# A change to a kernel

A Trainium2 kernel in raw Bass. Each change is traced through the code before it is run; then its result is given, and at the end why.

## The inputs

The reference program's inputs, by name, type and shape:

~~~text
L0_attn_hidden_states: float32 [4, 512, 512]
L0_attn_wq: float32 [512, 512]
L0_attn_bq: float32 [512]
L0_attn_wk: float32 [512, 512]
L0_attn_bk: float32 [512]
L0_attn_wv: float32 [512, 512]
L0_attn_bv: float32 [512]
L0_attn_wl: float32 [512, 512]
L0_attn_bl: float32 [512]
L0_ffn_w1: float32 [1376, 512]
L0_ffn_w2: float32 [1376, 512]
L0_ffn_w3: float32 [512, 1376]
~~~

## The kernel

This version passes the check below. Parts that the changes do not touch are left out, as marked.

~~~python
from contextlib import ExitStack
import numpy as np
import concourse.bass as bass
from concourse import mybir
F32 = mybir.dt.float32
F32R = mybir.dt.float32r
BF16 = mybir.dt.bfloat16
ALU = mybir.AluOpType
ACT = mybir.ActivationFunctionType
AX = mybir.AxisListType
P = 128
NF4 = np.array([-1.0, -0.6961928009986877, -0.5250730514526367, -0.39491748809814453,
# ... lines 13 to 16 left out
BOUNDS = (NF4[:-1] + NF4[1:]) * np.float32(0.5)
LEVELS = len(BOUNDS)
QBLOCK = 64
EPS = 1e-5
TINY = 1.2e-38
STEEP = float(2.0 ** 64)
def level_bound(i):
    b = BOUNDS[i]
    return float(b if NF4[i + 1] > 0 else np.nextafter(b, np.float32(2.0), dtype=np.float32))
def layer_kernel(nc, x, wq, bq, wk, bk, wv, bv, w1, w2, w3, out):
    B, S, E = x.shape
    T = B * S
    KC = E // P
    H, D = 32, 16
    HID = w1.shape[0]
    NJ = -(-HID // P)
    HLAST = HID - (NJ - 1) * P
    TB = 256
    NB = T // TB
    NT = TB // P
    Q4 = 4
    TI = TB // Q4
    GI = 16
# ... lines 40 to 43 left out
    JA = 5
    J_OF = [range(JA), range(JA, NJ)]
    BLOCKS_A = JA * P * E // (P * QBLOCK)
    BLOCKS_B = (HID - JA * P) * E // (P * QBLOCK)
    BLOCKS_3 = HID * E // (P * QBLOCK)
    NA, N_B, N3 = (-(-b // NB) for b in (BLOCKS_A, BLOCKS_B, BLOCKS_3))
    NJH = max(len(js) for js in J_OF)
    QN = 2 * NA + N3
    FA, FB, F3 = NA * QBLOCK, N_B * QBLOCK, N3 * QBLOCK
    CHAINS = [(0, 2 * FA), (2 * FA, 2 * FA + F3)]
# ... lines 54 to 61 stand in the diff
    qk_d = nc.dram_tensor("qk_parts", [2, 3, E, T], BF16, kind="Internal").ap()
    v_d = nc.dram_tensor("v_feature_major", [E, T], F32, kind="Internal").ap()
    xT_d = nc.dram_tensor("x_feature_major", [E, T], F32, kind="Internal").ap()
    ctx_d = nc.dram_tensor("context_feature_major", [E, T], F32, kind="Internal").ap()
    x1_d = nc.dram_tensor("x1_feature_major", [E, T], F32, kind="Internal").ap()
    dq_d = nc.dram_tensor("dequantised", [3, HID * E], F32, kind="Internal").ap()
    def features(t, t0, n=TB):
        return t.rearrange("(c p) t -> p c t", p=P)[:, :, bass.ds(t0, n)]
    with ExitStack() as both, ExitStack() as first:
        def sb(name, shape, dt, stack=first):
            return stack.enter_context(nc.sbuf_tensor(name, shape, dt))
        def sem(name):
            return both.enter_context(nc.semaphore(name))
        def bank(name, n):
# ... lines 76 to 81 stand in the diff
        def in_part(lo, hi):
            return part[:, lo:hi].rearrange("p a e -> p (a e)")
        ctx = in_part(0, 4)[0:Q4 * D].rearrange("p (h i) -> p h i", h=H)
        y1 = in_part(4, 6).rearrange("p (c t) -> p c t", c=KC)
        ctxT = in_part(6, 8).rearrange("p (c t) -> p c t", c=KC)
# ... lines 87 to 97 stand in the diff
        x_h = sb("x_h", [P, KC, TB], F32R)
        x_l = sb("x_l", [P, KC, TB], F32R)
        qk = sb("qk", [P, 2, KC, TB], F32)
# ... lines 101 to 110 left out
        nf_raw = sb("nf_raw", [P, QN * QBLOCK], F32)
        nf_w = sb("nf_w", [P, QN * QBLOCK], F32)
        nf_acc = sb("nf_acc", [P, QN * QBLOCK], F32)
        nf_y = sb("nf_y", [P, NY, FY], F32)
# ... lines 115 to 120 left out
        second = both
        f1_h = sb("f1_h", [P, 2, KC, NJ * P], F32R, second)
        f1_l = sb("f1_l", [P, 2, KC, NJ * P], F32R, second)
        f3_h = sb("f3_h", [P, NJ, E], F32R, second)
        f3_l = sb("f3_l", [P, NJ, E], F32R, second)
        NS = 5
        stg = sb("stg", [P, NS + 1, KC, P], F32, second)
        x1 = sb("x1", [P, KC, TB], F32, second)
        x1_h = sb("x1_h", [P, KC, TB], F32R, second)
        x1_l = sb("x1_l", [P, KC, TB], F32R, second)
        silu = sb("silu", [P, 2, TB], F32, second)
        hid = silu
        hid_h = sb("hid_h", [P, NJH, TB], F32R, second)
        hid_l = sb("hid_l", [P, NJH, TB], F32R, second)
        nb_w = sb("nb_w", [P, 2 * FB], F32, second)
        rest = stg[:].rearrange("p s c k -> p (s c k)")
        nb_y = rest[:, 0:NYB * 2 * FB].rearrange("p (y f) -> p y f", y=NYB)
        nb_acc = rest[:, NYB * 2 * FB:(NYB + 1) * 2 * FB]
# ... lines 139 to 144 stand in the diff
        ve2 = sb("ve2", [P, 2], F32, second)
        rstd2 = sb("rstd2", [P, 2], F32, second)
        nmr2 = sb("nmr2", [P, 2], F32, second)
# ... lines 148 to 207 left out
        s_nst = sem("s_nst")
        s_bld = sem("s_bld")
        s_bmax = sem("s_bmax")
# ... lines 211 to 216 stand in the diff
        s_bst = sem("s_bst")
        s_stg = [sem(f"s_stg{i}") for i in range(NS + 1)]
        s_pad = sem("s_pad")
# ... lines 220 to 223 left out
        s_x1h = sem("s_x1h")
        s_x1l = sem("s_x1l")
        s_gu = sem("s_gu")
# ... lines 227 to 240 left out
        def wait(eng, s, value):
            if not (isinstance(value, int) and value <= 0):
                eng.wait_ge(s, value)
        def waits(eng, *pairs):
            for s, v in pairs:
                if not isinstance(v, int):
# ... lines 247 to 258 left out
        def iterations(eng, body, between=lambda stages: None):
            body(0, True, False, False)
            body(1, True, True, False)
            with eng.Fori(2, NB) as n:
                body(n, True, True, True)
            body(NB, False, True, True)
            body(NB + 1, False, False, True, between)
        def start_of(n, count, blocks):
            lap = count * NB - blocks
            return 0 if isinstance(n, int) and n == 0 else (n * count - lap) * QBLOCK
        def rows_view(t, lo, hi):
            return t[lo * E:hi * E].rearrange("(p f) -> p f", p=P)
        PARTS = [(rows_view(flat[w], 0, hi), rows_view(dq_d[w], 0, hi), blocks, count, col)
                 for w, hi, blocks, count, col in ((0, JA * P, BLOCKS_A, NA, 0), (1, JA * P, BLOCKS_A, NA, FA),
                                                   (2, HID, BLOCKS_3, N3, 2 * FA))]
# ... lines 274 to 279 stand in the diff
        prep = [(w, j) for j in J_OF[0] for w in range(3)]
        whole = J_OF[1][:-1]
# ... lines 282 to 289 stand in the diff
        turn = 0
        for w, j in prep:
            if j == NJ - 1:
                s = NS
            else:
                s = turn % NS
# ... lines 296 to 302 left out
        for i, s in enumerate(prep_slot):
            before = [k for k in range(i) if prep_slot[k] == s]
            prep_prev.append(before[-1] + 1 if before else 0)
        @block.sync
        def _(sp):
            def token(v):
                if not isinstance(v, int):
# ... lines 310 to 312 left out
            def places(n):
                at = [start_of(n, count, blocks) for _, _, blocks, count, _ in PARTS]
                for v in at:
                    if not isinstance(v, int):
                        sp.compute_val(v * 4)
                return at
            def load_x(n):
                t0 = token(n * TB)
                wait(sp, s_xtr, n)
                sp.dma_start(x_tok[:], xf[bass.ds(t0, TB), :].rearrange("(k p) e -> p k e", p=P)
                             ).then_inc(s_x, 16)
            def load_slice(n):
                at = places(n)
                wait(sp, s_nnorm, 2 * n)
                for w, (src, _, _, count, col) in enumerate(PARTS):
                    sp.dma_start(nf_raw[:, col:col + count * QBLOCK],
                                 src[:, bass.ds(at[w], count * QBLOCK)]).then_inc(s_nld, 16)
            def body(n, between=lambda stages: None):
                known = isinstance(n, int)
                proj, before = not known or n < NB, not known or 1 <= n <= NB
# ... lines 333 to 338 left out
                if ln:
# ... lines 340 to 342 left out
                    for q in range(Q4):
                        sp.dma_start(ctx_d.rearrange("(h d) s -> d h s", d=D)[:, :, bass.ds(tm[q], TI)],
# ... lines 345 to 349 left out
                if before:
                    t0 = [token((n - 1) * TB + q * TI) for q in range(Q4)]
                    waits(sp, (s_pv, NG * (n - 1)), (s_st_v, 16 * n))
                    for q in range(Q4):
                        sp.dma_start(v_bd[32 * q:32 * q + 32, q],
# ... lines 355 to 365 stand in the diff
                        if w != 1:
                            wait(sp, s_ndq, 2 * (n - 1) + (1 if w == 0 else 2))
                        sp.dma_start(dst[:, bass.ds(at[w], count * QBLOCK)],
                                     nf_acc[:, col:col + count * QBLOCK]).then_inc(s_nst, 16)
                if proj:
# ... lines 371 to 383 left out
                    for i, (stack, terms, s_st) in enumerate(((q_st, Q_TERMS, s_st_q), (k_st, K_TERMS, s_st_k))):
                        waits(sp, (s_st, 3 * 16 * (n + 1)), (s_score, NG * n))
                        for r, part in enumerate(terms):
                            sp.dma_start(stack[D * r:D * r + D],
                                         qk_d[i, part].rearrange("(h d) s -> d h s", d=D)[:, :, bass.ds(t0, TB)]
# ... lines 389 to 400 left out
            for i, v in enumerate((bq, bk, bv)):
                sp.dma_start(bias[:, i, :], v.rearrange("(c p) -> p c", p=P), allow_slow_non_contiguous=True
                             ).then_inc(s_bias, 16)
            for n in range(3):
                body(n)
            with sp.Fori(3, NB - 1) as n:
                body(n)
            for n in range(NB - 1, NB + 1):
                body(n)
            staged = [0]
            def stage(stages):
                lo = staged[0]
                staged[0] = hi = min(lo + stages, len(prep))
                for i in range(lo, hi):
                    w, j = prep[i]
                    wait(sp, s_ftr, prep_prev[i])
                    rows = HLAST if j == NJ - 1 else P
                    s = prep_slot[i]
                    if s == NS:
                        sp.wait_ge(s_pad, 1)
                    if w < 2:
                        view = dq_d[w].rearrange("(h e) -> h e", e=E)[j * P:j * P + rows, :]
                        sp.dma_start(stg[0:rows, s].rearrange("p c k -> p (c k)"), view).then_inc(s_stg[s], 16)
                    else:
                        view = dq_d[w].rearrange("(c p h) -> p c h", p=P, h=HID)[:, :, j * P:j * P + rows]
                        sp.dma_start(stg[:, s, :, 0:rows], view).then_inc(s_stg[s], 16)
            def known(n):
                return isinstance(n, int)
# ... lines 429 to 432 left out
            def load_x1(half, n):
                t0 = offset(n * TB)
                wait(sp, s_x1l, NB * half + n)
                sp.dma_start(x1[:], features(x1_d, t0)).then_inc(s_x1ld, 16)
            def load_slice_b(n):
# ... lines 438 to 472 stand in the diff
            load_x1(1, 1)
            store(0)
            with sp.Fori(2, NB) as n:
                load_x1(1, n)
# ... lines 477 to 481 left out
        def _(pool):
# ... lines 483 to 485 left out
            pool.memset(ones[:], 1.0).then_inc(s_const, 1)
# ... lines 487 to 489 left out
            for i in range(LEVELS):
                pool.memset(bound_b[:, i:i + 1], -level_bound(i) * STEEP).then_inc(s_const, 1)
            pool.memset(v_bd[:], 0.0).then_inc(s_const, 1)
            def body(n, proj, att, ln, between=lambda stages: None):
                if proj:
                    pool.wait_ge(s_xh, n + 1)
                    wait(pool, s_proj, 6 * n)
                    pool.tensor_tensor(x_l[:], xT[:], x_h[:].bitcast(F32), ALU.subtract).then_inc(s_xl, 1)
                    pool.wait_ge(s_nrec, n + 1)
                    wait(pool, s_ny, STEPS * n)
                    for lo, hi in CHAINS:
                        b0, b1 = lo // QBLOCK, hi // QBLOCK
                        pool.tensor_tensor(blocks_of(nf_w[:, lo:hi]), blocks_of(nf_raw[:, lo:hi]),
                                           nf_rec[:, b0:b1].unsqueeze(2).to_broadcast([P, b1 - b0, QBLOCK]),
                                           ALU.mult).then_inc(s_nnorm, 1)
                if att:
                    for i, (lo, hi) in enumerate(CHAINS):
                        if i == 0:
                            pool.wait_ge(s_nacc, STEPS * n)
                        v = blocks_of(nf_acc[:, lo:hi])
                        b0, b1 = lo // QBLOCK, hi // QBLOCK
                        pool.tensor_tensor(v, v, nf_scale[:, b0:b1].unsqueeze(2).to_broadcast([P, b1 - b0, QBLOCK]),
                                           ALU.mult).then_inc(s_ndq, 1)
                if proj:
                    wait(pool, s_ndq, 2 * n)
                    pool.tensor_tensor(nf_scale[:], nf_max[:], ones[:, 0:QN], ALU.mult).then_inc(s_nscale, 1)
                def remainders(i):
                    v = qk[:, i].rearrange("p c t -> p (c t)")
                    pool.wait_ge(s_part_h, 2 * n + i + 1)
                    pool.tensor_tensor(v, v, qk_part[:, i, 0], ALU.subtract).then_inc(s_part_r, 1)
                    pool.wait_ge(s_part_m, 2 * n + i + 1)
# ... lines 521 to 526 stand in the diff
                if proj:
                    remainders(1)
                if ln:
                    pool.wait_ge(s_ve, n - 1)
                    pool.tensor_tensor(rstd1[:], ve1[:], half_neg[:], ALU.pow).then_inc(s_rstd, 1)
                    pool.wait_ge(s_rstd, n - 1)
# ... lines 533 to 555 stand in the diff
            act.activation(ident_r[:], ident[:], ACT.Copy).then_inc(s_identr, 1)
            for i in range(3 * KC):
                act.wait_ge(s_wtr, i + 1)
                act.activation(w_h[:, i // KC, i % KC], prep_bank(i), ACT.Copy).then_inc(s_wh, 1)
            act.wait_ge(s_bias, 48)
            def body(n, proj, att, ln, between=lambda stages: None):
                def steep(lo, hi, unit):
                    for step in range(lo, hi):
# ... lines 564 to 566 left out
                        at = STEPS * unit + step
                        wait(act, s_nacc, at - NY + 1)
                        a, b = CHAINS[c]
                        act.activation(nf_y[:, step % NY, 0:b - a], nf_w[:, a:b], ACT.Identity,
                                       bias=bound_b[:, i:i + 1], scale=STEEP).then_inc(s_ny, 1)
# ... lines 572 to 576 left out
                def exp(g):
                    if att:
                        act.wait_ge(s_ssub, NG * (n - 1) + g + 1)
                        act.activation(prob[:, g * GI:(g + 1) * GI], prob[:, g * GI:(g + 1) * GI], ACT.Exp,
                                       scale=1.0 / float(np.sqrt(np.float32(D)))).then_inc(s_exp, 1)
# ... lines 582 to 591 left out
                if proj:
                    some(NY)
# ... lines 594 to 596 left out
                if proj:
# ... lines 598 to 601 left out
                    for u in range(6):
                        i, half = divmod(u, 2)
# ... lines 604 to 609 left out
                        for a in range(2):
                            c = 2 * half + a
                            dst = qk[:, i, c] if i < 2 else vT[:, c]
                            e = act.activation(dst, ps_a[:, u % 2, a * TB:a * TB + TB], ACT.Identity,
                                               bias=bias[:, i, c:c + 1])
# ... lines 615 to 629 left out
                for g in range(NG):
# ... lines 631 to 638 left out
                    if g == 1:
                        between(5)
# ... lines 641 to 647 left out
            prep_at = [0]
            def prepare(stages):
                lo = prep_at[0]
                prep_at[0] = hi = min(lo + stages, len(prep))
                for i in range(lo, hi):
                    w, j = prep[i]
                    act.wait_ge(s_ftr, i + 1)
                    src = prep_bank(i)
                    if w < 2:
                        dst, src = f1_h[:, w, :, j * P:(j + 1) * P], src.rearrange("p (c k) -> p c k", c=KC)
# ... lines 658 to 664 stand in the diff
                wait(act, s_gu, done)
                act.activation(x1_h[:], x1[:], ACT.Copy).then_inc(s_x1h, 1)
# ... lines 667 to 683 stand in the diff
                        wait(act, s_down, NT * block_n)
                    act.activation(hid_h[:, j], hid[:, j % 2], ACT.Copy).then_inc(s_hh, 1)
                for j in range(nj):
                    act.wait_ge(s_gu, done + j + 1)
                    wait(act, s_hl, done + j - 1)
                    wait(act, s_hh, done + j - 1)
                    act.activation(silu[:, j % 2], gu(j)[:, 0:TB], ACT.Silu).then_inc(s_silu, 1)
                    if j:
# ... lines 692 to 698 stand in the diff
                    if half:
                        act.wait_ge(s_nmr2, NT * n + k + 1)
                        act.activation(o_tok[:, k], o_tok[:, k], ACT.Identity,
                                       bias=nmr2[:, k:k + 1], scale=rstd2[:, k:k + 1]).then_inc(s_o, 1)
                    else:
                        act.wait_ge(s_down, NT * n + k + 1)
                        act.activation(part[:, bass.ds(NT * n + k, 1), :].rearrange("p a e -> p (a e)"),
                                       ps_c[:, k], ACT.Copy).then_inc(s_part, 1)
# ... lines 707 to 714 stand in the diff
            ffn(1, NB - 1, last=True)
        @block.tensor
        def _(pe):
# ... lines 718 to 728 left out
            def three(dst, wh, wl, rh, rl, start, stop, skip=False):
                pe.matmul(dst, wh, rh, start=start, stop=False, skip_group_check=skip)
                pe.matmul(dst, wh, rl, start=False, stop=False, skip_group_check=skip)
                return pe.matmul(dst, wl, rh, start=False, stop=stop, skip_group_check=skip)
            def body(n, proj, att, ln, between=lambda stages: None):
# ... lines 734 to 744 left out
                def project(u):
                    if not proj:
                        return
                    i, half = divmod(u, 2)
                    wait(pe, s_evac, 6 * n + u - 1)
                    for a in range(2):
                        m = 2 * half + a
# ... lines 752 to 778 left out
                between(5)
# ... lines 780 to 786 left out
                if att:
                    b = n - 1
                    pe.wait_ge(s_ld_v, 16 * Q4 * (b + 1))
                    for g in range(NG):
                        pe.wait_ge(s_probT, NG * b + g + 1)
                        wait(pe, s_ctx, NG * b + g - 1)
                        for i in range(GI):
                            at = g * GI + i
                            t = pe.matmul(ps_c[0:Q4 * D, g % 2, i * H:(i + 1) * H],
                                          v_bd[:].rearrange("p a d i -> p (a d) i")[:, :, at],
                                          probT[:, at], start=True, stop=True)
                        t.then_inc(s_pv, 1)
                between(4)
                if ln:
# ... lines 801 to 806 left out
                    between(3)
                    pe.wait_ge(s_diag, n - 1)
                    for k in range(NT):
                        t = pe.matmul(ps_t[:, 0, k * P:(k + 1) * P], ones[:], diag1[:, k], start=True, stop=True)
                    t.then_inc(s_spread, 1)
                    between(2)
                    pe.wait_ge(s_x1, n - 1)
            prep_at = [0]
            def prepare(stages):
                lo = prep_at[0]
                prep_at[0] = hi = min(lo + stages, len(prep))
                for i in range(lo, hi):
                    pe.wait_ge(s_stg[prep_slot[i]], 16 * prep_count[i])
                    if i < 4:
                        pe.wait_ge(s_evac, 6 * NB)
                    elif i < 3 * JA or i >= 3 * JA + 4:
                        pe.wait_ge(s_fl, i - 3)
                    else:
                        pe.wait_ge(s_hid, JA * NB)
                    for c in range(KC):
                        t = pe.transpose(prep_bank(i)[:, c * P:(c + 1) * P], stg[:, prep_slot[i], c], ident[:])
                    t.then_inc(s_ftr, 1)
                if hi in (3 * JA, len(prep)):
                    pe.wait_ge(s_fh, hi)
                    pe.wait_ge(s_fl, hi)
            iterations(pe, body, prepare)
            prepare(3 * JA - prep_at[0])
            def ffn(half, n):
                nj, block_n = len(J_OF[half]), NB * half + n
                done = len(J_OF[0]) * NB * half + nj * n
                pe.wait_ge(s_x1h, block_n + 1)
                pe.wait_ge(s_x1l, block_n + 1)
                for j, chunk in enumerate(J_OF[half]):
                    cols = slice(chunk * P, (chunk + 1) * P)
                    wait(pe, s_hid, done + j - 3 if j > 3 else done)
                    for w in range(2):
                        for c in range(KC):
                            t = three(gu(j)[:, w * TB:(w + 1) * TB], f1_h[:, w, c, cols], f1_l[:, w, c, cols],
                                      x1_h[:, c], x1_l[:, c], c == 0, c == KC - 1)
                    t.then_inc(s_gu, 1)
                    if not half and j == nj // 2:
                        for k in range(NT):
                            wait(pe, s_part, NT * (n - 1) + k + 1)
                            for c in range(KC):
                                for x_part in (x1_h, x1_l):
                                    pe.matmul(ps_c[:, k, c * P:(c + 1) * P], x_part[:, c, k * P:(k + 1) * P],
                                              ident_r[:], start=(c == 0 and x_part is x1_h), stop=False,
                                              skip_group_check=True)
                for k in range(NT):
                    tok = slice(k * P, (k + 1) * P)
                    if half:
                        wait(pe, s_sum, NT * (n - 1) + k + 1)
                    for j, chunk in enumerate(J_OF[half]):
                        if k == 0:
                            pe.wait_ge(s_hh, done + j + 1)
                            pe.wait_ge(s_hl, done + j + 1)
                        t = three(ps_c[:, k], hid_h[:, j, tok], hid_l[:, j, tok], f3_h[:, chunk], f3_l[:, chunk],
                                  half == 1 and j == 0, j == nj - 1, skip=not half)
                    t.then_inc(s_down, 1)
            pe.wait_ge(s_identr, 1)
            ffn(0, 0)
            with pe.Fori(1, NB) as n:
                ffn(0, n)
            prepare(len(prep))
            pe.wait_ge(s_part, NT * NB)
            ffn(1, 0)
            with pe.Fori(1, NB) as n:
                ffn(1, n)
        @block.vector
        def _(dve):
            for i in range(3 * KC):
                dve.wait_ge(s_wh, i + 1)
                dve.tensor_tensor(w_l[:, i // KC, i % KC], prep_bank(i), w_h[:, i // KC, i % KC].bitcast(F32),
                                  ALU.subtract).then_inc(s_wl, 1)
            def body(n, proj, att, ln, between=lambda stages: None):
                def scales():
                    dve.wait_ge(s_nld, 3 * 16 * (n + 1))
                    wait(dve, s_nscale, n)
                    dve.tensor_reduce(nf_max[:], blocks_of(nf_raw[:]), AX.X, ALU.max, apply_absolute_value=True
                                      ).then_inc(s_nmax, 1)
                    dve.wait_ge(s_nmax, n + 1)
                    dve.tensor_scalar(nf_den[:], nf_max[:], TINY, None, ALU.max).then_inc(s_nden, 1)
                    dve.wait_ge(s_nden, n + 1)
                    wait(dve, s_nnorm, 2 * n)
                    dve.reciprocal(nf_rec[:], nf_den[:]).then_inc(s_nrec, 1)
                def lift(lo, hi, unit):
                    for step in range(lo, hi):
                        i, c = divmod(step, 2)
                        at = STEPS * unit + step
                        a, b = CHAINS[c]
                        y, acc = nf_y[:, step % NY, 0:b - a], nf_acc[:, a:b]
                        if step == 0:
                            wait(dve, s_nst, 3 * 16 * unit)
                        dve.wait_ge(s_ny, at + 1)
                        if i == 0:
                            dve.tensor_scalar(acc, y, float(NF4[1]), float(NF4[0]), ALU.min, ALU.max
                                              ).then_inc(s_nacc, 1)
                        else:
                            dve.wait_ge(s_nacc, at - 1)
                            dve.scalar_tensor_tensor(out=acc, in0=y, scalar=float(NF4[i + 1]), in1=acc,
# ... lines 907 to 916 left out
                def wide(t, g):
                    return part_of(t, g).unsqueeze(2).to_broadcast([P, GI, H])
                def biggest(g):
                    dve.wait_ge(s_score, NG * b + g + 1)
                    dve.tensor_reduce(part_of(smax, g), scores_of(g), AX.X, ALU.max).then_inc(s_smax, 1)
                def scores_of(g):
                    return ps_s[:, g % 2].rearrange("p (i t) -> p i t", t=H)
                def shift(g):
                    dve.wait_ge(s_smax, NG * b + g + 1)
                    dve.tensor_tensor(part_of(prob, g), scores_of(g), wide(smax, g), ALU.subtract
                                      ).then_inc(s_ssub, 1)
                def total(g):
                    dve.wait_ge(s_exp, NG * b + g + 1)
                    dve.tensor_reduce(part_of(ssum, g), part_of(prob, g), AX.X, ALU.add).then_inc(s_ssum, 1)
                def invert(g):
                    dve.wait_ge(s_ssum, NG * b + g + 1)
                    dve.reciprocal(part_of(srec, g), part_of(ssum, g)).then_inc(s_srec, 1)
                def normalise(g):
                    dve.wait_ge(s_srec, NG * b + g + 1)
                    dve.tensor_tensor(part_of(prob, g), part_of(prob, g), wide(srec, g), ALU.mult
# ... lines 937 to 960 left out
                between(5)
                if ln:
                    dve.wait_ge(s_mean, n - 1)
                    dve.tensor_tensor(y1[:], y1[:], ps_t[:, 0, 0:TB].unsqueeze(1).to_broadcast([P, KC, TB]),
                                      ALU.subtract).then_inc(s_cen, 1)
                some(8)
                between(4)
# ... lines 968 to 971 left out
                between(5)
                if ln:
                    dve.wait_ge(s_spread, n - 1)
                    dve.tensor_tensor(y1[:], y1[:], ps_t[:, 0, 0:TB].unsqueeze(1).to_broadcast([P, KC, TB]),
                                      ALU.mult).then_inc(s_x1, 1)
                some(STEPS)
            prep_at = [0]
            def prepare(stages):
                lo = prep_at[0]
                prep_at[0] = hi = min(lo + stages, len(prep))
                for i in range(lo, hi):
                    w, j = prep[i]
                    dve.wait_ge(s_fh, i + 1)
                    src = prep_bank(i)
                    if w < 2:
                        at = (slice(None), w, slice(None), slice(j * P, (j + 1) * P))
                        hi, lo = f1_h[at], f1_l[at]
                        src = src.rearrange("p (c k) -> p c k", c=KC)
# ... lines 990 to 1036 stand in the diff
                                      ).then_inc(s_hid, 1)
# ... lines 1038 to 1046 stand in the diff
                for k in range(NT):
                    at = NT * n + k + 1
                    dve.wait_ge(s_down, NT * NB + at)
                    wait(dve, s_out[k], 16 * n)
                    dve.tensor_tensor(o_tok[:, k], ps_c[:, k],
                                      part[:, bass.ds(NT * n + k, 1), :].rearrange("p a e -> p (a e)"), ALU.add
                                      ).then_inc(s_sum, 1)
                    dve.wait_ge(s_sum, at)
                    dve.bn_stats(st6[:, k], o_tok[:, k]).then_inc(s_bn, 1)
                    hold(dve, s_bn, at)
                    dve.bn_aggr(mv[:, k], st6[:, k]).then_inc(s_mv, 1)
                    dve.wait_ge(s_mv, at)
                    dve.tensor_scalar(ve2[:, k:k + 1], mv[:, k, 1:2], EPS, None, ALU.add).then_inc(s_ve2, 1)
                    dve.wait_ge(s_rstd2, at)
                    wait(dve, s_o, at - NT)
# ... lines 1062 to 1074 stand in the diff
                ffn(1, n)
            ffn(1, NB - 1, last=True)
_INS = ["L0_attn_hidden_states", "L0_attn_wq", "L0_attn_bq", "L0_attn_wk", "L0_attn_bk", "L0_attn_wv",
# ... lines 1078 to 1092 left out
~~~

## The check

Each version is built for the chip and then run in the instruction-level simulator with its race detector on. The run must end, and the outputs must be finite and agree with the reference within bounds. A version can fail by a data race, a semaphore race, a deadlock, NaN or inf, wrong values, a read of memory that it has not written, or a refusal by the build. The simulator fills memory that was never written with NaN and refuses most reads of bytes that still belong to an earlier tile.

## Change 1, to the kernel above

~~~diff
--- before.py
+++ after.py
@@ -54,8 +54,9 @@
     FY = max(2 * FA, F3)
     STEPS = 2 * LEVELS
     LATE = 4
+    FIRST_B = (10, 2, 3)
     N_CONST = 4
-    NY, NYB = 5, 3
+    NY, NYF, NYB = 5, 2, 3
     xf = x.rearrange("b s e -> (b s) e")
     of = out.rearrange("b s e -> (b s) e")
     flat = [w.rearrange("a b -> (a b)") for w in (w1, w2, w3)]
@@ -76,6 +77,7 @@
             return both.enter_context(nc.psum_tensor(name, [P, n, 512], F32))
         ident = sb("ident", [P, P], F32, both)
         ident_r = sb("ident_r", [P, P], F32R, both)
+        ones = sb("ones", [P, P], F32, both)
         half_neg = sb("half_neg", [P, NT], F32, both)
         bound_b = sb("bound_b", [P, LEVELS], F32, both)
         part = sb("part", [P, T // P, E], F32, both)
@@ -87,11 +89,13 @@
         diag1 = in_part(8, 9)[:, 0:NT * P].rearrange("p (k m) -> p k m", k=NT)
         ve1 = in_part(9, 10)[:, 0:NT]
         rstd1 = in_part(9, 10)[:, NT:2 * NT]
-        ones = in_part(9, 10)[:, P:2 * P]
         mean_w = in_part(9, 10)[:, 2 * P:3 * P]
         vT = in_part(10, 12).rearrange("p (c t) -> p c t", c=KC)
         x_tok = part[:, 12:14]
         xT = in_part(14, 16).rearrange("p (c t) -> p c t", c=KC)
+        first_b = in_part(10, 16)
+        fb_w, fb_acc = first_b[:, 0:2 * FB], first_b[:, 2 * FB:4 * FB]
+        fb_y = first_b[:, 4 * FB:(4 + 2 * NYF) * FB].rearrange("p (y f) -> p y f", y=NYF)
         w_h = sb("w_h", [P, 3, KC, E], F32R)
         w_l = sb("w_l", [P, 3, KC, E], F32R)
         bias = sb("bias", [P, 3, KC], F32)
@@ -139,6 +143,7 @@
         o_tok = rest[:, 0:NT * E].rearrange("p (k e) -> p k e", k=NT)
         nb_max = sb("nb_max", [P, 2 * N_B], F32, second)
         nb_den = sb("nb_den", [P, 2 * N_B], F32, second)
+        nb_scale = sb("nb_scale", [P, 2 * N_B], F32, second)
         nb_rec = sb("nb_rec", [P, 2 * N_B], F32, second)
         st6 = sb("st6", [P, 2, 6], F32, second)
         mv = sb("mv", [P, 2, 2], F32, second)
@@ -211,6 +216,7 @@
         s_bden = sem("s_bden")
         s_brec = sem("s_brec")
         s_bnorm = sem("s_bnorm")
+        s_bscale = sem("s_bscale")
         s_by = sem("s_by")
         s_bacc = sem("s_bacc")
         s_bdq = sem("s_bdq")
@@ -274,6 +280,8 @@
         PARTS_B = [(rows_view(flat[w], JA * P, HID), rows_view(dq_d[w], JA * P, HID), w * FB) for w in range(2)]
         def blocks_of(t):
             return t.rearrange("p (b k) -> p b k", k=QBLOCK)
+        def slice_buffers(n):
+            return (fb_w, fb_acc, fb_y, NYF) if isinstance(n, int) and n == 0 else (nb_w[:], nb_acc, nb_y, NYB)
         def gu(j):
             return (ps_a, ps_s)[(j // 2) % 2][:, j % 2]
         block = both.enter_context(nc.Block())
@@ -282,8 +290,6 @@
         prep += [(2, j) for j in whole] + [(w, j) for j in whole for w in range(2)]
         for w in range(3):
             prep.insert(3 * JA + 4 + 4 * w, (2 - w, NJ - 1))
-        EARLY = NYB * 2 * FB // (KC * P)
-        assert 3 * JA % NS == 0
         prep_slot = []
         prep_count = []
         used = [0] * (NS + 1)
@@ -355,11 +361,11 @@
                                      v_d.rearrange("(t d) s -> t d s", d=D)[:, :, bass.ds(t0[q], TI)]
                                      ).then_inc(s_ld_v, 16)
                 if ln:
-                    between(5)
                     waits(sp, (s_var, m), (s_st_ctx, 16 * Q4 * (m + 1)))
                     sp.dma_start(ctxT[:], features(ctx_d, tm[0])).then_inc(s_ld_ln, 16)
                     wait(sp, s_st_x1, 16 * m)
                     sp.dma_start(y1[:], features(xT_d, tm[0])).then_inc(s_ld_ln, 16)
+                    between(5)
                 if before:
                     at = places(n - 1)
                     for w, (_, dst, _, count, col) in enumerate(PARTS):
@@ -438,35 +444,33 @@
                 at = offset(start_of(n, N_B, BLOCKS_B))
                 wait(sp, s_by, LEVELS * n)
                 for src, _, col in PARTS_B:
-                    sp.dma_start(nb_w[:, col:col + FB], src[:, bass.ds(at, FB)]).then_inc(s_bld, 16)
+                    sp.dma_start(slice_buffers(n)[0][:, col:col + FB], src[:, bass.ds(at, FB)]).then_inc(s_bld, 16)
             def store_slice(n):
                 at = offset(start_of(n, N_B, BLOCKS_B))
                 wait(sp, s_bdq, n + 1)
                 for _, dst, col in PARTS_B:
-                    sp.dma_start(dst[:, bass.ds(at, FB)], nb_acc[:, col:col + FB]).then_inc(s_bst, 16)
+                    sp.dma_start(dst[:, bass.ds(at, FB)], slice_buffers(n)[1][:, col:col + FB]).then_inc(s_bst, 16)
             def store(n):
                 for k in range(NT):
                     t0 = offset(n * TB + k * P)
                     wait(sp, s_o, NT * n + k + 1)
                     sp.dma_start(of[bass.ds(t0, P), :], o_tok[:, k]).then_inc(s_out[k], 16)
             attention_over(sp)
+            load_slice_b(0)
             stage(NS)
             load_x1(0, 0)
-            load_slice_b(0)
             body(NB + 1, stage)
             stage(3 * JA - staged[0])
+            load_slice_b(1)
+            store_slice(0)
             body(NB + 2)
             phase_1_over(sp)
             load_x1(0, 1)
-            load_slice_b(1)
-            store_slice(0)
-            with sp.Fori(2, NB) as n:
-                load_x1(0, n)
-                load_slice_b(n)
-                store_slice(n - 1)
+            with sp.Fori(1, NB - 1) as n:
+                load_x1(0, n + 1)
+                load_slice_b(n + 1)
+                store_slice(n)
             load_x1(1, 0)
-            sp.wait_ge(s_bacc, LEVELS * NB)
-            stage(min(EARLY, NS))
             store_slice(NB - 1)
             sp.wait_ge(s_bst, 2 * 16 * NB)
             stage(len(prep))
@@ -521,6 +525,7 @@
                     pool.tensor_tensor(qk_part[:, i, 2], v, qk_part[:, i, 1], ALU.subtract).then_inc(s_part_l, 1)
                 if proj:
                     remainders(0)
+                between(0)
                 if ln:
                     pool.wait_ge(s_ld_ln, 32 * (n - 1))
                     pool.tensor_tensor(y1[:], y1[:], ctxT[:], ALU.add).then_inc(s_y, 1)
@@ -533,23 +538,40 @@
                     pool.tensor_tensor(diag1[:], ident[:].unsqueeze(1).to_broadcast([P, NT, P]),
                                        rstd1[:].unsqueeze(2).to_broadcast([P, NT, P]), ALU.mult
                                        ).then_inc(s_diag, 1)
-            iterations(pool, body)
-            def slice_b(n):
+            def normalise_b(n):
                 pool.wait_ge(s_brec, n + 1)
-                v = blocks_of(nb_w[:])
+                v = blocks_of(slice_buffers(n)[0])
                 pool.tensor_tensor(v, v, nb_rec[:].unsqueeze(2).to_broadcast([P, 2 * N_B, QBLOCK]), ALU.mult
                                    ).then_inc(s_bnorm, 1)
+                wait(pool, s_bdq, n)
+                pool.tensor_tensor(nb_scale[:], nb_max[:], ones[:, 0:2 * N_B], ALU.mult).then_inc(s_bscale, 1)
+            def dequantise_b(n):
                 pool.wait_ge(s_bacc, LEVELS * (n + 1))
-                v = blocks_of(nb_acc[:])
-                pool.tensor_tensor(v, v, nb_max[:].unsqueeze(2).to_broadcast([P, 2 * N_B, QBLOCK]), ALU.mult
+                v = blocks_of(slice_buffers(n)[1])
+                pool.tensor_tensor(v, v, nb_scale[:].unsqueeze(2).to_broadcast([P, 2 * N_B, QBLOCK]), ALU.mult
                                    ).then_inc(s_bdq, 1)
-            with pool.Fori(0, NB) as n:
-                slice_b(n)
-            with pool.Fori(0, NB) as n:
+            def split(half, n):
+                before = len(J_OF[0]) * NB * half + len(J_OF[half]) * (n + 1)
+                pool.wait_ge(s_x1h, NB * half + n + 2)
+                wait(pool, s_gu, before)
+                pool.tensor_tensor(x1_l[:], x1[:], x1_h[:].bitcast(F32), ALU.subtract).then_inc(s_x1l, 1)
+            def rstd(n):
                 for k in range(NT):
                     pool.wait_ge(s_ve2, NT * n + k + 1)
                     pool.tensor_tensor(rstd2[:, k:k + 1], ve2[:, k:k + 1], half_neg[:, 0:1], ALU.pow
                                        ).then_inc(s_rstd2, 1)
+            iterations(pool, body, lambda stages: normalise_b(0))
+            dequantise_b(0)
+            split(0, -1)
+            with pool.Fori(0, NB - 1) as n:
+                normalise_b(n + 1)
+                split(0, n)
+                dequantise_b(n + 1)
+            split(0, NB - 1)
+            with pool.Fori(0, NB - 1) as n:
+                split(1, n)
+                rstd(n)
+            rstd(NB - 1)
         @block.scalar
         def _(act):
             act.wait_ge(s_const, N_CONST + 1 + LEVELS)
@@ -658,7 +680,24 @@
                     else:
                         dst = f3_h[:, j]
                     act.activation(dst, src, ACT.Copy).then_inc(s_fh, 1)
-            iterations(act, body, prepare)
+            step_b = [0]
+            def steep_b(steps, n):
+                w, _, y, ring = slice_buffers(n)
+                for i in range(step_b[0], min(step_b[0] + steps, LEVELS)):
+                    if i == 0:
+                        act.wait_ge(s_bnorm, n + 1)
+                    wait(act, s_bacc, LEVELS * n + i - ring + 1)
+                    act.activation(y[:, i % ring], w, ACT.Identity,
+                                   bias=bound_b[:, i:i + 1], scale=STEEP).then_inc(s_by, 1)
+                step_b[0] = min(step_b[0] + steps, LEVELS)
+            def between(stages):
+                prepare(stages)
+                steep_b(FIRST_B[0] + NYF, 0)
+            iterations(act, body, between)
+            prepare(4)
+            steep_b(FIRST_B[1], 0)
+            prepare(5)
+            steep_b(LEVELS, 0)
             prepare(3 * JA - prep_at[0])
             def split(block_n, done):
                 act.wait_ge(s_x1ld, 16 * (block_n + 1))
@@ -667,17 +706,10 @@
             def ffn(half, n, last=False):
                 nj, block_n = len(J_OF[half]), NB * half + n
                 done = len(J_OF[0]) * NB * half + nj * n
-                level = [0]
+                step_b[0] = 0
                 def some(k):
-                    if half:
-                        return
-                    for i in range(level[0], min(level[0] + k, LEVELS)):
-                        if i == 0:
-                            act.wait_ge(s_bnorm, n + 1)
-                        wait(act, s_bacc, LEVELS * n + i - NYB + 1)
-                        act.activation(nb_y[:, i % NYB], nb_w[:], ACT.Identity,
-                                       bias=bound_b[:, i:i + 1], scale=STEEP).then_inc(s_by, 1)
-                    level[0] = min(level[0] + k, LEVELS)
+                    if not half and not last:
+                        steep_b(k, n + 1)
                 def high(j):
                     act.wait_ge(s_hid, done + j + 1)
                     if j == 0:
@@ -692,7 +724,7 @@
                         high(j - 1)
                         some(2)
                 high(nj - 1)
-                if not last:
+                if not (half and last):
                     split(block_n + 1, done + nj)
                 some(LEVELS)
                 for k in range(NT):
@@ -707,8 +739,9 @@
             split(0, 0)
             phase_1_over(act)
             ffn(0, 0)
-            with act.Fori(1, NB) as n:
+            with act.Fori(1, NB - 1) as n:
                 ffn(0, n)
+            ffn(0, NB - 1, last=True)
             prepare(len(prep))
             with act.Fori(0, NB - 1) as n:
                 ffn(1, n)
@@ -990,47 +1023,51 @@
                     else:
                         hi, lo = f3_h[:, j], f3_l[:, j]
                     dve.tensor_tensor(lo, src, hi.bitcast(F32), ALU.subtract).then_inc(s_fl, 1)
-            iterations(dve, body, prepare)
+            def scales_b(n):
+                dve.wait_ge(s_bld, 2 * 16 * (n + 1))
+                wait(dve, s_bscale, n)
+                dve.tensor_reduce(nb_max[:], blocks_of(slice_buffers(n)[0]), AX.X, ALU.max,
+                                  apply_absolute_value=True).then_inc(s_bmax, 1)
+                dve.wait_ge(s_bmax, n + 1)
+                dve.tensor_scalar(nb_den[:], nb_max[:], TINY, None, ALU.max).then_inc(s_bden, 1)
+                dve.wait_ge(s_bden, n + 1)
+                dve.reciprocal(nb_rec[:], nb_den[:]).then_inc(s_brec, 1)
+            step_b = [0]
+            def lift_b(steps, n):
+                _, acc, y, ring = slice_buffers(n)
+                for i in range(step_b[0], min(step_b[0] + steps, LEVELS)):
+                    if i == 0:
+                        wait(dve, s_bst, 2 * 16 * n)
+                    dve.wait_ge(s_by, LEVELS * n + i + 1)
+                    if i == 0:
+                        dve.tensor_scalar(acc, y[:, 0], float(NF4[1]), float(NF4[0]), ALU.min, ALU.max
+                                          ).then_inc(s_bacc, 1)
+                    else:
+                        dve.wait_ge(s_bacc, LEVELS * n + i)
+                        dve.scalar_tensor_tensor(out=acc, in0=y[:, i % ring], scalar=float(NF4[i + 1]), in1=acc,
+                                                 op0=ALU.min, op1=ALU.max).then_inc(s_bacc, 1)
+                step_b[0] = min(step_b[0] + steps, LEVELS)
+            turns = iter(FIRST_B)
+            def between(stages):
+                if stages and prep_at[0] == 0:
+                    scales_b(0)
+                prepare(stages)
+                lift_b(next(turns), 0)
+            iterations(dve, body, between)
             prepare(3 * JA - prep_at[0])
-            def split(block_n, done):
-                dve.wait_ge(s_x1h, block_n + 1)
-                wait(dve, s_gu, done)
-                dve.tensor_tensor(x1_l[:], x1[:], x1_h[:].bitcast(F32), ALU.subtract).then_inc(s_x1l, 1)
             def ffn(half, n, last=False):
                 nj, block_n = len(J_OF[half]), NB * half + n
                 done = len(J_OF[0]) * NB * half + nj * n
-                level = [0]
+                step_b[0] = 0
                 def some(k):
-                    if half:
-                        return
-                    for i in range(level[0], min(level[0] + k, LEVELS)):
-                        if i == 0:
-                            wait(dve, s_bst, 2 * 16 * n)
-                        dve.wait_ge(s_by, LEVELS * n + i + 1)
-                        y = nb_y[:, i % NYB]
-                        if i == 0:
-                            dve.tensor_scalar(nb_acc[:], y, float(NF4[1]), float(NF4[0]), ALU.min, ALU.max
-                                              ).then_inc(s_bacc, 1)
-                        else:
-                            dve.wait_ge(s_bacc, LEVELS * n + i)
-                            dve.scalar_tensor_tensor(out=nb_acc[:], in0=y, scalar=float(NF4[i + 1]), in1=nb_acc[:],
-                                                     op0=ALU.min, op1=ALU.max).then_inc(s_bacc, 1)
-                    level[0] = min(level[0] + k, LEVELS)
+                    if not half and not last:
+                        lift_b(k, n + 1)
                 def low(j):
                     dve.wait_ge(s_hh, done + j + 1)
                     dve.tensor_tensor(hid_l[:, j], hid[:, j % 2], hid_h[:, j].bitcast(F32), ALU.subtract
                                       ).then_inc(s_hl, 1)
-                def scales_b():
-                    dve.wait_ge(s_bld, 2 * 16 * (n + 1))
-                    wait(dve, s_bdq, n)
-                    dve.tensor_reduce(nb_max[:], blocks_of(nb_w[:]), AX.X, ALU.max, apply_absolute_value=True
-                                      ).then_inc(s_bmax, 1)
-                    dve.wait_ge(s_bmax, n + 1)
-                    dve.tensor_scalar(nb_den[:], nb_max[:], TINY, None, ALU.max).then_inc(s_bden, 1)
-                    dve.wait_ge(s_bden, n + 1)
-                    dve.reciprocal(nb_rec[:], nb_den[:]).then_inc(s_brec, 1)
-                if not half:
-                    scales_b()
+                if not half and not last:
+                    scales_b(n + 1)
                 for j in range(nj):
                     dve.wait_ge(s_silu, done + j + 1)
                     dve.tensor_tensor(hid[:, j % 2], silu[:, j % 2], gu(j)[:, TB:2 * TB], ALU.mult
@@ -1038,9 +1075,10 @@
                     if j:
                         low(j - 1)
                         some(2)
+                    if j == 1 and last and not half:
+                        dve.wait_ge(s_bst, 2 * 16 * NB)
+                        dve.memset(stg[:, NS], 0.0).then_inc(s_pad, 1)
                 low(nj - 1)
-                if not last:
-                    split(block_n + 1, done + nj)
                 some(LEVELS)
                 if not half:
                     return
@@ -1062,13 +1100,10 @@
                     dve.scalar_tensor_tensor(out=nmr2[:, k:k + 1], in0=mv[:, k, 0:1], scalar=-1.0,
                                              in1=rstd2[:, k:k + 1], op0=ALU.mult, op1=ALU.mult
                                              ).then_inc(s_nmr2, 1)
-            split(0, 0)
             ffn(0, 0)
-            with dve.Fori(1, NB) as n:
+            with dve.Fori(1, NB - 1) as n:
                 ffn(0, n)
-            prepare(EARLY)
-            dve.wait_ge(s_bst, 2 * 16 * NB)
-            dve.memset(stg[:, NS], 0.0).then_inc(s_pad, 1)
+            ffn(0, NB - 1, last=True)
             prepare(len(prep))
             ffn(1, 0)
             with dve.Fori(1, NB - 1) as n:
~~~

### Trace

1. Diff by hunk.
- `FIRST_B = (10, 2, 3)`, `NYF = 2`.
- `ones` leaves `part` row 9 for its own SBUF.
- `fb_w`, `fb_acc`, `fb_y` alias `part` rows 10 to 15.
- New `nb_scale` and `s_bscale`; `slice_buffers(n)` picks fb for integer 0, otherwise nb.
- `EARLY` goes. Sync's `between(5)` follows the y1 load; slice 0 loads before staging, and slices run one block ahead.
- Pool gains `between(0)`, `normalise_b`, `dequantise_b` and `split`; DVE loses `split`.
- Act and DVE get `steep_b` and `lift_b`; the pad memset moves into the last `ffn(0, ...)`.

2. Do the fb views fit? Rows 10 to 15 hold 6*512 = 3072 floats when E = 32*16 = 512. fb needs 4FB + 2*2*FB = 8FB. The existing `nb_y` plus `nb_acc` also take 6FB + 2FB = 8FB inside `stg`, which has 6*512 = 3072 floats. The same bound covers both, so FB is at most 384.

3. Space: `ones` adds 512 bytes and `nb_scale` at most 48. The tensors in the left-out lines are not printed, so the full total cannot be formed.

4. Are rows 10 to 15 free when slice 0 loads? `vT` is covered in sync's earlier body by `(s_st_v, 16 * n)` at n = NB. `x_tok` is consumed before the last projection. No wait for the last xT store is printed, and the body of `attention_over` is left out. This stays open and carries no verdict. Later, `part` rows 10 and up are written in ffn(0,5); slice 1's first lift already waits `s_bst` 32, and Act depends on those lifts.

5. Does slice 0 deadlock?
- DVE's first `between(5)` runs `scales_b(0)` (needs `s_bld` 32, already issued), prepares 5, then lifts 0 to 9.
- Pool's `normalise_b(0)` needs only `s_brec` 1. Act prepares 5 and runs 12 steps; step 11 waits `s_bacc` 10, which those lifts supply.
- DVE's `between(4)` needs `s_fh` 9, from Act's `prepare(4)` after its body. Lifts 10 and 11 use `s_by` 12, already posted.
- Act steps 12 and 13 wait `s_bacc` 11 and 12. Then `prepare(5)` to 14 uses PE's `between(3)` and `between(2)`.
- PE's stage 13 waits `s_fl` 10, which DVE's third `between(5)` supplies. Step 14 waits `s_bacc` 13, from lift 12.
- The turns add up to 15 levels. On the printed calls no cycle appears.

6. Staging: sync stages 5 before the body and 5 after the y1 load. Stage 9 waits an `s_ftr` that PE has posted by its `between(4)`. `load_slice_b(1)` waits `s_by` 15 and `store_slice(0)` waits `s_bdq` 1; both come from work that does not need body(NB + 2). This closes.

7. Loop trips.
- Sync n = 1: `load_x1(0, 2)` needs `s_x1l` 2, from Pool `split(0, 0)`; that needs `s_x1h` 2 and `s_gu` 5. `load_slice_b(2)` needs `s_by` 30, from ffn(0,0). `store_slice(1)` needs `s_bdq` 2, from the first Pool trip.
- A middle n has the same offsets.
- Last: sync n = NB-2 loads slice NB-1, and `store_slice(NB - 1)` follows with `s_bdq` NB. Act's ffn(0,NB-1) skips slices but still splits block NB, whose x1 is loaded by `load_x1(1, 0)`.
- Pool then posts `s_x1l` NB+1, and half 1 adds NB-1, giving 2NB. `rstd` follows each split and Act splits before its k loop, so no cycle.

8. Pad: `dve.wait_ge(s_bst, 2 * 16 * NB)` precedes the memset of `stg[:, NS]`, whose bytes alias `nb_acc`. The last store depends on slice NB-1, done in ffn(0,NB-2). Staging waits the same value. Closed by that wait.

9. `nb_max` and `nb_rec` reuse: DVE waits `s_bscale` n before rewriting `nb_max`. The increment sits on the Pool instruction behind the normalise that reads `nb_rec`, and Pool is FIFO per core. That closes in the direction from Pool to DVE.

10. Who orders `nb_scale` on Pool? It is written by `pool.tensor_tensor(nb_scale[:], nb_max[:], ones[:, 0:2 * N_B], ALU.mult).then_inc(s_bscale, 1)`. `dequantise_b` reads it after only `pool.wait_ge(s_bacc, LEVELS * (n + 1))`. Does `s_bacc` imply `s_bscale`? For slice 1, `s_bacc` 30 needs `s_by` 30, which needs `s_bnorm` 2. That increment belongs to the instruction before the `nb_scale` write. DVE's wait on `s_bscale` 2 comes only in scales for slice 2, after slice 1's lifts. `split(0, 0)` in between waits `s_x1h` and `s_gu`, neither posted after the write. Thus no wait covers it. Slice 0 is luckier: the layer norm between them contains `pool.wait_ge(s_rstd, n - 1)`, a later Pool completion.

11. Does the same engine close that? The Trainium skill's GPSIMD page says consecutive Pool instructions are not a barrier between cores; here each partition stays on one core, so the hazard is mild on silicon. The kernel's own lines treat same-engine order as insufficient: Pool waits its own `s_rstd` before reading `rstd1`, waits `s_ndq` before rewriting `nf_scale`, and Act waits its own `s_hh` before rewriting `silu`. For `nf_scale` the read is covered in steady state, since the next `s_nrec` follows DVE's wait on `s_nscale`; in the last block Act's reply `s_part_m` follows a later Pool `s_part_r`. `nb_scale` has no such loop.

12. Weighing: counts, aliases and slots balance. The faults left are the unwaited read of `nb_scale` from slice 1 on, on every schedule if the detector needs a semaphore within Pool, and the xT store, for which no wait is printed. Values would probably be right, so the detector would be what speaks. The forecast is a data race, with a pass quite possible if Pool's program order counts.

Verdict before the run: it fails with a data race (chance of passing: 46 in 100).

### Result

The version failed with a data race.

~~~text
RaceCondition: Single-core race (core 0)
READ(nb_scale) without proper synchronization with prior op WRITE(nb_scale) which is Pool instruction #136, but this READ is only synchronized with Pool instructions through #135.
Prior Instruction I-839 :  PL TensorTensor wait:S[s_bdq]>=R[Pool_tmp_836] out=[dt.float32@nb_scale_set:[[12, 128], [1, 12]]] in=[dt.float32@nb_max_set:[[12, 128], [1, 12]], dt.float32@ones_set:[[128, 128], [1, 12]]] op=AluOpType.mult  update:S[s_bscale]++1
Current Instruction I-848 :  PL TensorTensor wait:S[s_bacc]>=R[Pool_tmp_845] out=[dt.float32@stg_set+2304:[[3072, 128], [1, 768]]] in=[dt.float32@stg_set+2304:[[3072, 128], [1, 768]], dt.float32@nb_scale_set:[[12, 128], [1, 12], [0, 64]]] op=AluOpType.mult  update:S[s_bdq]++1
~~~

## Trying a fix

Step 10 found it. Prior I-839, Pool #136, is the `nb_scale` write that increments `s_bscale`; current I-848 is the `dequantise_b` read, at `stg_set+2304` and so of a slice after 0, covered only through #135, the normalise. The repair needs Pool's own wait for `s_bscale` n + 1.

~~~diff
--- before.py
+++ after.py
@@ -548,4 +548,5 @@
             def dequantise_b(n):
                 pool.wait_ge(s_bacc, LEVELS * (n + 1))
+                pool.wait_ge(s_bscale, n + 1)
                 v = blocks_of(slice_buffers(n)[1])
                 pool.tensor_tensor(v, v, nb_scale[:].unsqueeze(2).to_broadcast([P, 2 * N_B, QBLOCK]), ALU.mult
~~~

Slice n's increment is number n + 1 of `s_bscale` and is issued earlier on Pool, behind a wait for `s_bdq` n only, so the new wait closes the read and adds no cycle. It takes no space and changes no count. The remaining risk is a later fault that the first hid, in the last block, the staging after the slices or half 1. Their printed counts balance, so a pass is likely. Chance of passing: 85 in 100.

The patched version passed the check.

The run confirms that Pool's own wait closes the read and that no later fault was hidden; the patched version was not run on a chip. The patch cures the missing order, and for slice 0, which `s_rstd` covers, the wait is spare. It gives up no part of the change. The forecast's "behind a wait for `s_bdq` n only" is false: `normalise_b` first has `pool.wait_ge(s_brec, n + 1)`.

## Why change 1 failed

The rule, as the message shows it for Pool, is that a read needs a wait or an explicit drain that covers the write, even when both are on one engine. Before the change `dequantise_b`'s work read `nb_max`, which DVE wrote and Pool's wait for `s_brec` covered. Likely only the checker objects, and a chip would give the right values: all operands start at partition 0, so each core reads what it wrote itself (inferred, not run).

The trace in hindsight. The forecast of a data race was right, though it still gave 46 in 100 to a pass. Step 10 decided it and holds, and its remark that slice 0 is covered fits a message that names a later slice. Step 4 left the order after the last xT store open on left-out lines, and step 11's "Act's reply `s_part_m`" rests on left-out lines too. The patched version leaves both as they are and passes, so for the simulator they are settled, not for a chip. Step 12's doubt whether Pool's program order counts is settled by the message: program order alone does not cover the read.

To carry over. When a change copies a value on one engine so that its source can be reused early, follow the reader's semaphore chain back and check that it reaches the copy itself, or a later compute instruction or explicit drain on the copy's engine, not just the instruction before it.
